# A change to a kernel

A Trainium2 kernel in raw Bass. Each change is traced through the code before it is run; then its result is given, and at the end why.

## The inputs

From the reference program:

~~~python
kernel_name = 'mk_seq_preln_d1_jaxref_r8_eccf03'
_drawn_inputs = setup_inputs
def setup_inputs(seed: int=0):
    np.random.seed(seed)
    _w = jnp.asarray
    def _L0_attn_setup():
        import jax, jax.numpy as jnp
        import numpy as np
        BATCH, SEQ, HIDDEN = (2, 512, 512)
        HEADS, HEAD_DIM, BLOCK = (32, 128, 32)
        LAYER_IDX, N_LAYERS = (1, 32)
        EPS = 1e-05
        def _decays():
            base = 1.0 / 2.0 ** (8.0 / HEADS)
            exponent = jnp.arange(HEADS, dtype=jnp.float32) + 1.0
            factor = 1.0 - LAYER_IDX / (N_LAYERS - 1 + 1e-05) + 1e-05
            slope = (base ** exponent * factor)[:, None, None]
            r = jnp.arange(BLOCK, dtype=jnp.float32) + 1.0
            q_decay = jnp.exp(-slope * r[:, None])
            k_decay = jnp.exp(-slope * (BLOCK - r)[:, None])
            diff = r[:, None] - r[None, :]
            diag = slope[None] * diff[None, None]
            diag = jnp.where(diag >= 0, -diag, -jnp.inf)
            diag_decay = jnp.exp(diag)
            block_decay = jnp.exp(-slope * BLOCK)
            return (q_decay, k_decay, diag_decay, block_decay)
        key = jax.random.key(seed)
        ks = jax.random.split(key, 5)
        s = 0.02
        return {'hidden_states': jax.random.normal(ks[0], (BATCH, SEQ, HIDDEN), jnp.float32), 'qkv_w': jax.random.normal(ks[1], (3 * HEADS * HEAD_DIM, HIDDEN), jnp.float32) * s, 'out_w': jax.random.normal(ks[2], (HIDDEN, HEADS * HEAD_DIM), jnp.float32) * s, 'gate_w': jax.random.normal(ks[3], (HEADS * HEAD_DIM, HIDDEN), jnp.float32) * s, 'norm_w': jnp.ones((HEADS * HEAD_DIM,), jnp.float32)}
    _L0_attn_in = _L0_attn_setup()
    def _L0_ffn_setup():
        import jax, jax.numpy as jnp
        import numpy as np
        TOP_K = 2
        key = jax.random.key(seed)
        k0, k1, k2 = jax.random.split(key, 3)
        B, S, D, H, E = (4, 256, 512, 512, 8)
        sc = 1.0 / np.sqrt(D).astype(np.float32)
        x = jax.random.normal(k0, (B, S, D), dtype=jnp.float32)
        W_gate = jax.random.normal(k1, (D, E), dtype=jnp.float32) * sc
        b_gate = jnp.zeros((E,), dtype=jnp.float32)
        W_e = jax.random.normal(k2, (E, D, H), dtype=jnp.float32) * sc
        b_e = jnp.zeros((E, H), dtype=jnp.float32)
        return {'x': x, 'W_gate': W_gate, 'b_gate': b_gate, 'W_e': W_e, 'b_e': b_e}
    _L0_ffn_in = _L0_ffn_setup()
    _d = {'L0_attn_hidden_states': _L0_attn_in['hidden_states'], 'L0_attn_qkv_w': _L0_attn_in['qkv_w'], 'L0_attn_out_w': _L0_attn_in['out_w'], 'L0_attn_gate_w': _L0_attn_in['gate_w'], 'L0_attn_norm_w': _L0_attn_in['norm_w'], 'L0_ffn_W_gate': _L0_ffn_in['W_gate'], 'L0_ffn_b_gate': _L0_ffn_in['b_gate'], 'L0_ffn_W_e': _L0_ffn_in['W_e'], 'L0_ffn_b_e': _L0_ffn_in['b_e']}
    _x0 = _d['L0_attn_hidden_states']
    _d['L0_attn_hidden_states'] = jax.random.normal(jax.random.fold_in(jax.random.key(seed), 1), (1, 1024, 512), dtype=_x0.dtype)
    del _x0
    return _d
def setup_inputs(seed=0):
    import zlib
    import numpy as np
    out = dict(_drawn_inputs(seed))
    spreads = {'L0_attn_norm_w': (1.0, 0.2), 'L0_ffn_b_gate': (0.0, 0.1), 'L0_ffn_b_e': (0.0, 0.1)}
    factors = {}
    for name, (base, spread) in spreads.items():
        noise = np.random.default_rng([zlib.crc32(name.encode()), seed]).standard_normal(out[name].shape)
        drawn = base * np.exp(spread * noise) if base else spread * noise
        out[name] = jnp.asarray(drawn.astype(out[name].dtype))
    for name, factor in factors.items():
        out[name] = (out[name] * factor).astype(out[name].dtype)
    return out
~~~

## The kernel

This version passes the check below. Parts that the changes do not touch are left out, as marked.

~~~python
from contextlib import ExitStack
import numpy as np
import concourse.bass as bass
from concourse import mybir
from concourse.alu_op_type import AluOpType as ALU
F32 = mybir.dt.float32
F32R = mybir.dt.float32r
BF16 = mybir.dt.bfloat16
I32 = mybir.dt.int32
ACT = mybir.ActivationFunctionType
AX_X = mybir.AxisListType.X
P = 128
TOKENS, HID = 1024, 512
HEADS, HD = 32, 128
EXPERTS, TOP_K = 8, 2
EPS = 1e-5
TILES = TOKENS // P
HC = HID // P
HALF = TOKENS // 2
WCOLS = 3 * HD + 2 * HD
V0 = 3 * HD
BANKS = 6
ORDER = [("q", 0), ("k", 0), ("q", 1), ("k", 1), ("g", 0), ("g", 1)]
COL = {"q": 0, "k": HD, "g": 2 * HD}
PIECES = BANKS * HC // TILES
MASK, QD, KD, BD, NW = 0, HD, 2 * HD, 2 * HD + 1, 2 * HD + 2
CCOLS = 2 * HD + 3
KVN = TILES - 1
LAST = HEADS + 2
FIRST = 4
ROW = HID + 4
IDC = HID
SLOT_TILES = (TOP_K * TOKENS + EXPERTS * (P - 1)) // P
AREA = TOKENS
DUMMY = EXPERTS * AREA // P
TRI = 0
KTH = TRI + EXPERTS * EXPERTS
FULL = KTH + TOP_K
SLOT = FULL + EXPERTS
ENDS = SLOT + SLOT_TILES
BASE = ENDS + EXPERTS * EXPERTS
UPPER = BASE + EXPERTS
RCOLS = UPPER + P
class Phase:
    def __init__(self, base, reg=None):
        self.base, self.reg, self.half = base, reg, base % 2
    def times(self, n, plus=0):
        c = n * self.base + plus
        return c if self.reg is None else self.reg * (2 * n) + c
    def pair(self, n, plus=0):
        c = n * (self.base // 2) + plus
        return c if self.reg is None else self.reg * n + c
    def flags(self):
        if self.reg is not None:
            return True, True, self.half == 1, True
        g = self.base
        return 1 <= g <= HEADS, g < HEADS, self.half == 1 and 3 <= g < HEADS, g >= 2
def need(eng, semaphore, value):
    if not isinstance(value, int) or value > 0:
        eng.wait_ge(semaphore, value)
def layer(nc, x, weights, experts, head_consts, w_gate, b_gate, b_exp, route_consts, out):
    with ExitStack() as ctx:
        def sb(name, shape, dt=F32):
            return ctx.enter_context(nc.sbuf_tensor(name, shape, dt))
        def here():
            return (nc.sbuf_base + 31) // 32 * 32
        def over(name, shape, place, dt=F32):
            return nc.alloc_sbuf_tensor_at(name, shape, dt, offset=place)
        def psum(name):
            return ctx.enter_context(nc.psum_tensor(name, [P, 512], F32))
        def sem(name):
            return ctx.enter_context(nc.semaphore(name))
        early = here()
# ... lines 74 to 81 left out
        qT1, kT1, gT1, qdT1 = (sb(n, [P, TOKENS]) for n in ("qT1", "kT1", "gT1", "qdT1"))
        at_rows = here()
        raw1 = sb("raw1", [P, HC, WCOLS])
        at_hi1 = here()
        wh1 = sb("wh1", [P, HC, WCOLS], F32R)
        at_lo1 = here()
        wl1 = sb("wl1", [P, HC, WCOLS], F32R)
        at_hi0 = here()
        gh = [sb(f"gh{j}", [P, TOKENS], F32R) for j in range(2)]
        at_lo0 = here()
        gl = [sb(f"gl{j}", [P, TOKENS], F32R) for j in range(2)]
        at_turned = here()
        v = sb("v", [P, TILES, 2 * HD])
        raw, wh, wl = [raw0, raw1], [wh0, wh1], [wl0, wl1]
        qT, kT, gT, qdT = [qT0, qT1], [kT0, kT1], [gT0, gT1], [qdT0, qdT1]
        at_x = here()
        xs = sb("xs", [P, TILES, HID])
        yacc = sb("yacc", [P, TILES, ROW])
        cst = [sb(f"cst{j}", [P, CCOLS]) for j in range(2)]
        kn_sb = sb("kn", [P, HD])
        pm_sb = sb("pm", [P, P])
        kv = [sb(f"kv{j}", [P, HD]) for j in range(2)]
        sq = [sb(f"sq{j}", [P, HALF]) for j in range(2)]
        gt = [sb(f"gt{j}", [P, HALF]) for j in range(2)]
        sqacc = sb("sqacc", [P, TOKENS])
        ident = sb("ident", [P, P])
        ones = sb("ones", [P, 2])
        stats = sb("stats", [P, TILES, 6])
        mv = sb("mv", [P, TILES, 2])
        var = sb("var", [P, TILES])
# ... lines 112 to 117 left out
        blank = sb("blank", [P, ROW])
# ... lines 119 to 127 left out
        same = sb("same", [P, 2, EXPERTS, EXPERTS])
        rank = sb("rank", [P, 2, EXPERTS])
        pick = sb("pick", [P, 2, TOP_K, EXPERTS])
        spots = sb("spots", [P, 2, TOP_K])
        slots = sb("slots", [P, TILES, TOP_K], I32)
        full = sb("full", [P, EXPERTS, EXPERTS])
        count = sb("count", [P, EXPERTS])
        ends = sb("ends", [P, EXPERTS])
        past = sb("past", [P, SLOT_TILES, EXPERTS])
        which = sb("which", [P, SLOT_TILES])
        start = sb("start", [P, SLOT_TILES])
        slot_expert = sb("slot_expert", [P, SLOT_TILES], I32)
        slot_tile = sb("slot_tile", [P, SLOT_TILES], I32)
        we = over("we", [P, EXPERTS, HC * HID], early)
        gxh, gxl = ([over(f"{n}{j}", [P, HC, P], at_split + (2 * j + k) * 4 * HC * P, F32R) for j in range(2)]
                    for k, n in enumerate(("gxh", "gxl")))
        be = over("be", [P, EXPERTS, HID], at_bias)
        rows = [over(f"rows{j}", [P, ROW], at_rows + 4 * (HID + 8) * j) for j in range(4)]
        weh = [over(f"weh{j}", [P, HC, HID], at, F32R) for j, at in enumerate((at_hi0, at_hi1, at_x))]
        wel = [over(f"wel{j}", [P, HC, HID], at, F32R)
               for j, at in enumerate((at_lo0, at_lo1, at_x + 4 * HC * HID))]
        xT = [over(f"xT{j}", [P, HC, P], at_turned + 4 * HC * P * j) for j in range(2)]
        z, relu = gt, sq
        ps_proj = [psum(f"ps_proj{j}") for j in range(2)]
        ps_vo = psum("ps_vo")
        ps_t = psum("ps_t")
        ps_s = psum("ps_s")
        ps_kv = psum("ps_kv")
        ps_o = [psum(f"ps_o{j}") for j in range(2)]
        ps_out = [ps_vo, ps_proj[0], ps_proj[1], ps_kv]
        ps_lg = [ps_s, ps_kv]
        slots_at = nc.dram_tensor("slots_at", (DUMMY + 1, P, ROW), F32).ap()
        slot_rows = slots_at.rearrange("n p c -> (n p) c")
        x_in = [sem(f"x_in{t}") for t in range(TILES)]
        raw_in = [sem(f"raw_in{j}") for j in range(2)]
        cst_in = [sem(f"cst_in{j}") for j in range(2)]
        small_in = sem("small_in")
        blank_made = sem("blank_made")
        ids_made = sem("ids_made")
        blanked = sem("blanked")
        we_in = sem("we_in")
        be_in = sem("be_in")
        out_sent = sem("out_sent")
        ident_made = sem("ident_made")
        zeroed = sem("zeroed")
        yacc_zeroed = sem("yacc_zeroed")
# ... lines 174 to 202 left out
        x2_ready = sem("x2_ready")
# ... lines 204 to 211 left out
        slot_ready = sem("slot_ready")
        scattered = sem("scattered")
        total_done = sem("total_done")
        plan_ready = sem("plan_ready")
        rows_in = [sem(f"rows_in{j}") for j in range(4)]
        gt_turned = sem("gt_turned")
        gxh_ready = sem("gxh_ready")
        gxl_ready = sem("gxl_ready")
        weh_ready = sem("weh_ready")
        wel_ready = sem("wel_ready")
        wel_rest = sem("wel_rest")
        f_done = sem("f_done")
        z_ready = sem("z_ready")
        relu_ready = sem("relu_ready")
        f_added = sem("f_added")
        step = sem("step")
        block = ctx.enter_context(nc.Block())
        G1 = TILES // 2
        G2 = 2
        GROUPS = TILES // G2
        WLAST = LAST // 2
        TAIL = (HEADS - 1) * TILES
        PAIRED = (HEADS // 2 - 1) * TILES
        PRE = 2
        ps_y = [ps_vo, ps_proj[0], ps_proj[1]]
        def chunk_buffers(project, s):
            if project or s % 2 == 0 or s > 4:
                return ps_t, ps_s, kn_sb, pm_sb
            return ps_proj[0], ps_proj[1], kT[0][:, 0:HD], kT[0][:, HD:HD + P]
        def loop(engine):
            return nc.Fori(0, (HEADS - FIRST) // 2, engines=[engine], hint_back_edge=True)
        @block.sync
        def _(sp):
            for t in range(G1):
                sp.dma_start(xs[:, t, :], x[t * P:(t + 1) * P, :]).then_inc(x_in[t], 16)
            sp.dma_start(raw[0][:, :, :], weights[0]).then_inc(raw_in[0], 16)
            for t in range(G1, TILES):
                sp.dma_start(xs[:, t, :], x[t * P:(t + 1) * P, :]).then_inc(x_in[t], 16)
            sp.dma_start(raw[1][:, :, :], weights[1]).then_inc(raw_in[1], 16)
            sp.dma_start(bg[:, :], b_gate.broadcast_to([P, EXPERTS])).then_inc(small_in, 16)
            sp.dma_start(rc[:, :], route_consts).then_inc(small_in, 16)
            sp.dma_start(wg[:, :, :], w_gate).then_inc(small_in, 16)
            sp.wait_ge(blank_made, 2)
            def phase(g):
                attend, project, goes_out, before = g.flags()
                j = g.half
                if project:
                    if before:
                        need(sp, gl_ready, g.times(2, -2))
                    sp.dma_start(cst[j][:, :], head_consts[g.times(1)]).then_inc(cst_in[j], 16)
                    need(sp, w_lo[j], g.pair(HC, HC))
                    sp.dma_start(raw[j][:, :, :], weights[g.times(1, 2)]).then_inc(raw_in[j], 16)
                    for k in range(2):
                        sp.dma_start(slots_at[g.times(2, k)], blank[:, :]).then_inc(blanked, 16)
            for g in range(FIRST):
                phase(Phase(g))
            with loop(mybir.EngineType.SP) as r:
                phase(Phase(FIRST, r))
                phase(Phase(FIRST + 1, r))
            sp.dma_start(slots_at[DUMMY], blank[:, :]).then_inc(blanked, 16)
            sp.wait_ge(w_lo[0], HC * WLAST)
            sp.wait_ge(proj_done, BANKS * HEADS)
            sp.wait_ge(v_done, TILES * HEADS // 2)
            sp.wait_ge(s_done, TAIL)
            sp.wait_ge(qd_ready, 2 * (HEADS - 1))
            for e in range(EXPERTS):
                sp.dma_start(we[:, e, :], experts[e]).then_inc(we_in, 16)
            sp.wait_ge(s_done, TILES * HEADS)
            sp.wait_ge(o_done, 2 * HEADS)
            sp.wait_ge(gt_ready, 2 * HEADS)
            sp.dma_start(be[:, :, :].rearrange("p e h -> p (e h)"),
                         b_exp.broadcast_to([P, EXPERTS * HID])).then_inc(be_in, 16)
            for t in range(TILES):
                sp.wait_ge(x2_ready, t + 1)
                sp.dma_start(out[t * P:(t + 1) * P, :], xs[:, t, :]).then_inc(out_sent, 16)
            sp.wait_ge(plan_ready, 2)
            sp.wait_ge(scattered, 16 * TILES * TOP_K)
            for n in range(SLOT_TILES):
                at = nc.sync.value_load(slot_tile[0:1, n:n + 1], min_val=0, max_val=DUMMY)
                if n >= 4:
                    sp.wait_ge(f_added, 16 * (n - 3))
                sp.dma_start(rows[n % 4][:, :], slots_at[at]).then_inc(rows_in[n % 4], 16)
            sp.wait_ge(out_sent, 16 * TILES)
        @block.gpsimd
        def _(pool):
            nc.gpsimd.memset(ident[:, :], 0.0).then_inc(ident_made, 1)
            pool.wait_ge(ident_made, 1)
            nc.gpsimd.affine_select(out=ident[:, :], in_=ident[:, :], compare_op=ALU.not_equal, fill=1.0,
                                    base=0, pattern=[[-1, P]], channel_multiplier=1).then_inc(ident_made, 1)
            nc.gpsimd.memset(ones[:, :], 1.0).then_inc(zeroed, 1)
            nc.gpsimd.memset(sqacc[:, :], 0.0).then_inc(zeroed, 1)
            nc.gpsimd.memset(blank[:, :], 0.0).then_inc(blank_made, 1)
            pool.wait_ge(blank_made, 1)
            nc.gpsimd.iota(blank[:, IDC:IDC + 1].bitcast(I32), [[0, 1]], base=TOKENS,
                           channel_multiplier=1).then_inc(blank_made, 1)
            for c in range(HC):
                pool.wait_ge(w_hi[0], c + 1)
                nc.gpsimd.tensor_tensor(wl[0][:, c, :], raw[0][:, c, :], wh[0][:, c, :].bitcast(F32),
                                        ALU.subtract).then_inc(w_lo[0], 1)
            pool.wait_ge(zeroed, 2)
            pool.wait_ge(xt_done, TILES)
            nc.gpsimd.memset(yacc[:, :, :], 0.0).then_inc(yacc_zeroed, 1)
            pool.wait_ge(yacc_zeroed, 1)
            nc.gpsimd.iota(yacc[:, :, IDC].bitcast(I32), [[P, TILES]], base=0,
                           channel_multiplier=1).then_inc(ids_made, 1)
            pool.wait_ge(small_in, 3 * 16)
            nc.gpsimd.tensor_copy(upper[:, :], rc[:, UPPER:UPPER + P]).then_inc(bits_ready, 1)
            nc.gpsimd.tensor_copy(base[:, :], rc[:, BASE:BASE + EXPERTS]).then_inc(bits_ready, 1)
            nc.gpsimd.memset(every[:, :], 1.0).then_inc(bits_ready, 1)
            def add_squares(g, head, k):
                pool.wait_ge(sq_ready, g.times(2, 2 * head + k + 1))
                need(pool, sq_added, g.times(2, 2 * head + k))
                cols = slice(k * HALF, (k + 1) * HALF)
                nc.gpsimd.tensor_tensor(sqacc[:, cols], sqacc[:, cols], sq[k][:, :], ALU.add).then_inc(sq_added, 1)
            def phase(g):
                attend, project, goes_out, before = g.flags()
                j = g.half
                if before:
                    add_squares(g, -2, 1)
                if project:
                    pool.wait_ge(cst_in[j], g.pair(16, 16))
                    for k in range(2):
                        pool.wait_ge(proj_ready, g.times(BANKS, 2 * k + 1))
                        cols = slice(k * HALF, (k + 1) * HALF)
                        nc.gpsimd.tensor_tensor(
                            qdT[j][:, cols].rearrange("p (c i) -> p c i", i=P),
                            qT[j][:, cols].rearrange("p (c i) -> p c i", i=P),
                            cst[j][:, QD:QD + P].unsqueeze(1).broadcast_to([P, HALF // P, P]),
                            ALU.mult).then_inc(qd_ready, 1)
                if attend:
                    add_squares(g, -1, 0)
            for g in range(FIRST):
                phase(Phase(g))
            with loop(mybir.EngineType.Pool) as r:
                phase(Phase(FIRST, r))
                phase(Phase(FIRST + 1, r))
            for g in (HEADS, HEADS + 1):
                phase(Phase(g))
            for t in range(G1, TILES):
                pool.wait_ge(y_scaled, t - G1 + 1)
                nc.gpsimd.tensor_tensor(xs[:, t, :], xs[:, t, :], yacc[:, t, 0:HID], ALU.add).then_inc(y_based, 1)
            pool.wait_ge(ids_made, 1)
            pool.wait_ge(blanked, 16 * (DUMMY + 1))
            for t in range(TILES):
                pool.wait_ge(xn_ready, TILES + t + 1)
                pool.wait_ge(slot_ready, t // G2 + 1)
                for k in range(TOP_K):
                    nc.gpsimd.indirect_dma_start(
                        slot_rows, bass.IndirectOffsetOnAxis(ap=slots[:, t, k:k + 1], axis=0),
                        yacc[:, t, :], None).then_inc(scattered, 16)
            def rest_lo(n):
                e = nc.gpsimd.value_load(slot_expert[0:1, n:n + 1], min_val=0, max_val=EXPERTS - 1)
                pool.wait_ge(weh_ready, 2 * n + 2)
                if n >= 3:
                    pool.wait_ge(f_done, n - 2)
                nc.gpsimd.tensor_tensor(wel[n % 3][:, HC - 1, :], we[:, e, (HC - 1) * HID:HC * HID],
                                        weh[n % 3][:, HC - 1, :].bitcast(F32), ALU.subtract).then_inc(wel_rest, 1)
            pool.wait_ge(plan_ready, 2)
            rest_lo(0)
            rest_lo(1)
            for n in range(SLOT_TILES):
                if n + 2 < SLOT_TILES:
                    rest_lo(n + 2)
                pool.wait_ge(relu_ready, n + 1)
                pool.wait_ge(rows_in[n % 4], 16 * (n // 4 + 1))
                if n == 0:
                    pool.wait_ge(out_sent, 16 * TILES)
                else:
                    pool.wait_ge(f_added, 16 * n)
                nc.gpsimd.indirect_dma_start(
                    out, bass.IndirectOffsetOnAxis(ap=rows[n % 4][:, IDC:IDC + 1].bitcast(I32), axis=0),
                    relu[n % 2][:, :], None, compute_op=ALU.add).then_inc(f_added, 16)
            pool.wait_ge(f_added, 16 * SLOT_TILES)
        @block.scalar
        def _(act):
            def roots(cols, count):
                act.wait_ge(var_ready, count)
                nc.scalar.activation(root[:, cols], var[:, cols], ACT.Sqrt).then_inc(root_ready, 1)
            def x_hi(n):
                t = n % TILES
                act.wait_ge(xt_done, n + 1)
                nc.scalar.activation(xh[:, :, t * P:(t + 1) * P],
                                     ps_o[n % 2][:, :].rearrange("p (c i) -> p c i", i=P),
                                     ACT.Copy).then_inc(xh_ready, 1)
            def w_hi_chunk(j, c, cols=WCOLS):
                nc.scalar.activation(wh[j][:, c, 0:cols], raw[j][:, c, 0:cols], ACT.Copy).then_inc(w_hi[j], 1)
# ... lines 398 to 401 left out
                def squares(head, k):
                    act.wait_ge(o_done, g.times(2, 2 * head + k + 1))
                    need(act, sq_added, g.times(2, 2 * head + k - 1))
                    nc.scalar.activation(sq[k][:, :], ps_o[k][:, :], ACT.Square).then_inc(sq_ready, 1)
                def gated_hi(head, k):
                    m = (j + head) % 2
                    act.wait_ge(gt_ready, g.times(2, 2 * head + k + 1))
                    nc.scalar.activation(gh[m][:, k * HALF:(k + 1) * HALF], gt[k][:, :], ACT.Copy,
                                         scale=cst[m][:, NW:NW + 1]).then_inc(gh_ready, 1)
# ... lines 411 to 480 left out
            def scale_y(t):
                act.wait_ge(rs_ready, 2)
                nc.scalar.activation(yacc[:, t, 0:HID], yacc[:, t, 0:HID], ACT.Copy,
                                     scale=rs[:, t:t + 1]).then_inc(y_scaled, 1)
            def x2_root(m):
                roots(slice(m * G2, (m + 1) * G2), PRE + 2 + m + (m > 0))
            def x2_norm(m):
                act.wait_ge(norm_ready, m + 1)
                for t in range(m * G2, (m + 1) * G2):
                    nc.scalar.activation(yacc[:, t, 0:HID], xs[:, t, :], ACT.Identity, bias=negm[:, t:t + 1],
                                         scale=rstd[:, t:t + 1]).then_inc(xn_ready, 1)
            def turned(t):
                act.wait_ge(xt_done, TILES + t + 1)
                if t >= 2:
                    act.wait_ge(logit_done, t - 1)
                nc.scalar.activation(xT[t % 2][:, :, :], ps_o[t % 2][:, :].rearrange("p (c i) -> p c i", i=P),
                                     ACT.Copy).then_inc(xT_ready, 1)
            def expert_hi(n):
                e = nc.scalar.value_load(slot_expert[0:1, n:n + 1], min_val=0, max_val=EXPERTS - 1)
                if n >= 3:
                    act.wait_ge(f_done, n - 2)
                if n == 2:
                    act.wait_ge(out_sent, 16 * TILES)
                for k in range(2):
                    cols = slice(k * 2 * HID, (k + 1) * 2 * HID)
                    nc.scalar.activation(weh[n % 3][:, 2 * k:2 * k + 2, :].rearrange("p c h -> p (c h)"),
                                         we[:, e, cols], ACT.Copy).then_inc(weh_ready, 1)
            def gathered_hi(n):
                act.wait_ge(gt_turned, n + 1)
                if n >= 2:
                    act.wait_ge(f_done, n - 1)
                nc.scalar.activation(gxh[n % 2][:, :, :], ps_o[n % 2][:, :].rearrange("p (c i) -> p c i", i=P),
                                     ACT.Copy).then_inc(gxh_ready, 1)
            def weigh(n):
                act.wait_ge(z_ready, n + 1)
                if n >= 2:
                    act.wait_ge(f_added, 16 * (n - 1))
                nc.scalar.activation(relu[n % 2][:, :], z[n % 2][:, :], ACT.Relu,
                                     scale=1.0 / TOP_K).then_inc(relu_ready, 1)
            x2_root(0)
            roots(slice(G1, TILES), PRE + 3)
            x2_norm(0)
            turned(0)
            turned(1)
            scale_y(G1)
            scale_y(G1 + 1)
            x2_root(1)
            x2_norm(1)
            turned(2)
# ... lines 530 to 532 left out
            for m in range(2, GROUPS):
# ... lines 534 to 536 left out
                turned(2 * m + 1)
            act.wait_ge(plan_ready, 2)
            act.wait_ge(we_in, 16 * EXPERTS)
            act.wait_ge(y_done, PAIRED + TILES)
# ... lines 541 to 550 left out
        def _(dve):
            links = [0]
            def link(ins):
                links[0] += 1
                ins.then_inc(step, 1)
                dve.wait_ge(step, links[0])
            def inverse_root(cols, count, dst):
                dve.wait_ge(root_ready, count)
                link(nc.vector.reciprocal(inv[:, cols], root[:, cols]))
                link(nc.vector.tensor_tensor(tmp[:, cols], inv[:, cols], inv[:, cols], ALU.mult))
                link(nc.vector.tensor_tensor(tmp[:, cols], tmp[:, cols], var[:, cols], ALU.mult))
                link(nc.vector.tensor_scalar(tmp[:, cols], tmp[:, cols], -0.5, 1.5, ALU.mult, ALU.add))
                link(nc.vector.tensor_tensor(dst[:, cols], inv[:, cols], tmp[:, cols], ALU.mult))
            def norm_stats(t):
                link(nc.vector.bn_stats(stats[:, t, :], xs[:, t, :]))
                link(nc.vector.bn_aggr(mv[:, t, :], stats[:, t, :]))
            def variances(cols):
                nc.vector.tensor_scalar(var[:, cols], mv[:, cols, 1], EPS, None, ALU.add).then_inc(var_ready, 1)
            def normalise(cols, count):
                inverse_root(cols, count, rstd)
                for t in range(cols.start, cols.stop):
                    nc.vector.tensor_scalar(yacc[:, t, 0:HID], xs[:, t, :], mv[:, t, 0:1], rstd[:, t:t + 1],
                                            ALU.subtract, ALU.mult).then_inc(xn_ready, 1)
            def x_lo(n):
                t = n % TILES
                dve.wait_ge(xh_ready, n + 1)
                cols = slice(t * P, (t + 1) * P)
                nc.vector.tensor_tensor(xl[:, :, cols], ps_o[n % 2][:, :].rearrange("p (c i) -> p c i", i=P),
                                        xh[:, :, cols].bitcast(F32), ALU.subtract).then_inc(xl_ready, 1)
            def w_lo_chunk(j, c, count, cols=WCOLS):
                dve.wait_ge(w_hi[j], count)
                nc.vector.tensor_tensor(wl[j][:, c, 0:cols], raw[j][:, c, 0:cols],
                                        wh[j][:, c, 0:cols].bitcast(F32), ALU.subtract).then_inc(w_lo[j], 1)
            def phase(g):
                attend, project, goes_out, before = g.flags()
                j = g.half
                prev = 1 - j
                def gated(head, k):
                    m = (j + head) % 2
                    dve.wait_ge(sq_ready, g.times(2, 2 * head + k + 1))
                    dve.wait_ge(proj_ready, g.times(BANKS, BANKS * head + 5 + k))
                    nc.vector.scalar_tensor_tensor(gt[k][:, :], gT[m][:, k * HALF:(k + 1) * HALF], 1.0,
                                                   ps_o[k][:, :], ALU.add, ALU.mult).then_inc(gt_ready, 1)
                def gated_lo(head, k):
                    m = (j + head) % 2
                    cols = slice(k * HALF, (k + 1) * HALF)
                    dve.wait_ge(gh_ready, g.times(2, 2 * head + k + 1))
                    nc.vector.scalar_tensor_tensor(gl[m][:, cols], gt[k][:, :], cst[m][:, NW:NW + 1],
                                                   gh[m][:, cols].bitcast(F32),
                                                   ALU.mult, ALU.subtract).then_inc(gl_ready, 1)
                def add_y(t):
                    if g.reg is None and g.base == 3 and t == 0:
                        dve.wait_ge(yacc_zeroed, 1)
                    dve.wait_ge(y_done, g.pair(TILES, t + 1 - TILES))
                    nc.vector.tensor_tensor(yacc[:, t, 0:HID], yacc[:, t, 0:HID], ps_vo[:, :], ALU.add).then_inc(y_added, 1)
                for s in range(TILES):
                    if attend:
                        if s == 0:
                            dve.wait_ge(cst_in[prev], g.pair(16, 16 * j))
                        dve.wait_ge(s_done, g.times(TILES, s + 1 - TILES))
                        _, pss, _, pm = chunk_buffers(project, s)
                        nc.vector.tensor_tensor(pm[:, :], pss[:, 0:P], cst[prev][:, MASK:MASK + P],
                                                ALU.mult).then_inc(pm_ready, 1)
                    if goes_out and s >= 1:
                        add_y(s - 1)
                    if before and s == 0:
                        gated(-2, 1)
                    if attend and s == 4:
                        gated(-1, 0)
                    if before and s == 1:
                        gated_lo(-2, 1)
                    if attend and s == 5:
                        gated_lo(-1, 0)
                    if attend and s < KVN:
                        dve.wait_ge(kv_done, g.times(KVN, s + 1 - KVN))
                        if s == 0:
                            nc.vector.tensor_copy(kv[1][:, :], ps_kv[:, 0:HD]).then_inc(kv_ready, 1)
                        else:
                            dve.wait_ge(kv_ready, g.times(KVN, s - KVN))
                            nc.vector.scalar_tensor_tensor(kv[(s + 1) % 2][:, :], kv[s % 2][:, :],
                                                           cst[prev][:, BD:BD + 1], ps_kv[:, 0:HD],
                                                           ALU.mult, ALU.add).then_inc(kv_ready, 1)
                    if g.reg is None and g.base == HEADS and s == 1:
                        dve.wait_ge(w_hi[1], HC * (WLAST - 1) + 1)
                        nc.vector.tensor_tensor(wl[1][:, :, V0:], raw[1][:, :, V0:], wh[1][:, :, V0:].bitcast(F32),
                                                ALU.subtract).then_inc(w_lo[1], 1)
                    elif s % 2 == 1 and (g.reg is not None or g.base + 1 < HEADS):
                        c = s // 2
                        w_lo_chunk(prev, c, g.pair(HC, c + 1 + HC * j))
                if goes_out:
                    add_y(TILES - 1)
# ... lines 642 to 660 left out
            def rms(k):
                cols = slice(k * G1, (k + 1) * G1)
                dve.wait_ge(rms_done, k + 1)
                nc.vector.tensor_scalar(var[:, cols], ps_o[k][:, 0:2 * G1:2], 1.0 / (HEADS * HD), EPS,
                                        ALU.mult, ALU.add).then_inc(var_ready, 1)
                inverse_root(cols, PRE + 1 + 2 * k, rs)
                nc.vector.tensor_scalar(rs[:, cols], rs[:, cols], 0.5, None, ALU.mult).then_inc(rs_ready, 1)
                dve.wait_ge(rs_ready, k + 1)
            def x2(t):
                dve.wait_ge(y_done, PAIRED + t + 1)
                if t >= G1:
                    dve.wait_ge(y_based, t - G1 + 1)
                nc.vector.scalar_tensor_tensor(xs[:, t, :], ps_y[t % 3][:, :], rs[:, t:t + 1], xs[:, t, :],
                                               ALU.mult, ALU.add).then_inc(x2_ready, 1)
                dve.wait_ge(x2_ready, t + 1)
            def group_x2(m):
                for t in range(m * G2, (m + 1) * G2):
                    x2(t)
                    norm_stats(t)
                variances(slice(m * G2, (m + 1) * G2))
            def group_norm(m):
                cols = slice(m * G2, (m + 1) * G2)
                inverse_root(cols, PRE + 2 + m + (m > 0), rstd)
                nc.vector.scalar_tensor_tensor(negm[:, cols], mv[:, cols, 0], -1.0, rstd[:, cols],
                                               ALU.mult, ALU.mult).then_inc(norm_ready, 1)
# ... lines 686 to 705 left out
            def place(m):
                pairs = [P, G2, TOP_K, EXPERTS]
                dve.wait_ge(place_done, G2 * (m + 1))
                spot = ps_t[:, 0:G2 * EXPERTS].rearrange("p (t e) -> p t e", t=G2).unsqueeze(2).broadcast_to(pairs)
                link(nc.vector.tensor_tensor(pick[:, :, :, :], pick[:, :, :, :], spot, ALU.mult))
                link(nc.vector.tensor_reduce(spots[:, :, :], pick[:, :, :, :], AX_X, ALU.add))
                nc.vector.tensor_copy(slots[:, m * G2:(m + 1) * G2, :], spots[:, :, :]).then_inc(slot_ready, 1)
            def plan():
                grid = [P, EXPERTS, EXPERTS]
# ... lines 715 to 718 left out
                upto = rc[:, ENDS:ENDS + EXPERTS * EXPERTS].rearrange("p (a b) -> p a b", a=EXPERTS)
                link(nc.vector.tensor_tensor(full[:, :, :], upto, count[:, :].unsqueeze(1).broadcast_to(grid), ALU.mult))
                link(nc.vector.tensor_reduce(ends[:, :], full[:, :, :], AX_X, ALU.add))
                wide = [P, SLOT_TILES, EXPERTS]
                numbers = rc[:, SLOT:SLOT + SLOT_TILES]
                link(nc.vector.tensor_tensor(past[:, :, :], ends[:, :].unsqueeze(1).broadcast_to(wide),
                                             numbers.unsqueeze(2).broadcast_to(wide), ALU.is_le))
                link(nc.vector.tensor_reduce(which[:, :], past[:, :, :], AX_X, ALU.add))
                nc.vector.tensor_scalar(slot_expert[:, :], which[:, :], float(EXPERTS - 1), None,
                                        ALU.min).then_inc(plan_ready, 1)
                link(nc.vector.tensor_tensor(past[:, :, :], past[:, :, :], count[:, :].unsqueeze(1).broadcast_to(wide), ALU.mult))
                link(nc.vector.tensor_reduce(start[:, :], past[:, :, :], AX_X, ALU.add))
                link(nc.vector.scalar_tensor_tensor(which[:, :], which[:, :], float(AREA // P), numbers, ALU.mult, ALU.add))
                link(nc.vector.tensor_tensor(start[:, :], which[:, :], start[:, :], ALU.subtract))
                nc.vector.tensor_scalar(slot_tile[:, :], start[:, :], float(DUMMY), None, ALU.min).then_inc(plan_ready, 1)
            def expert_lo(n):
                e = nc.vector.value_load(slot_expert[0:1, n:n + 1], min_val=0, max_val=EXPERTS - 1)
                if n >= 3:
                    dve.wait_ge(f_done, n - 2)
                for c0, c1 in ((0, 2), (2, 3)):
                    dve.wait_ge(weh_ready, 2 * n + 1 + c0 // 2)
                    nc.vector.tensor_tensor(wel[n % 3][:, c0:c1, :].rearrange("p c h -> p (c h)"),
                                            we[:, e, c0 * HID:c1 * HID],
                                            weh[n % 3][:, c0:c1, :].rearrange("p c h -> p (c h)").bitcast(F32),
                                            ALU.subtract).then_inc(wel_ready, 1)
                return e
            def gathered_lo(n):
                dve.wait_ge(gxh_ready, n + 1)
                if n >= 2:
                    dve.wait_ge(f_done, n - 1)
                nc.vector.tensor_tensor(gxl[n % 2][:, :, :], ps_o[n % 2][:, :].rearrange("p (c i) -> p c i", i=P),
                                        gxh[n % 2][:, :, :].bitcast(F32), ALU.subtract).then_inc(gxl_ready, 1)
            def add_bias(n, e):
                dve.wait_ge(f_done, n + 1)
                if n >= 2:
                    dve.wait_ge(relu_ready, n - 1)
                nc.vector.tensor_tensor(z[n % 2][:, :], ps_out[n % 4][:, :], be[:, e, :], ALU.add).then_inc(z_ready, 1)
            phase(Phase(HEADS))
            rms(0)
# ... lines 758 to 775 left out
            plan()
            dve.wait_ge(plan_ready, 2)
            dve.wait_ge(we_in, 16 * EXPERTS)
            dve.wait_ge(be_in, 16)
            held = [expert_lo(0), expert_lo(1)]
            gathered_lo(0)
            for n in range(SLOT_TILES):
                if n + 2 < SLOT_TILES:
                    held.append(expert_lo(n + 2))
                if n + 1 < SLOT_TILES:
                    gathered_lo(n + 1)
                add_bias(n, held[n])
        @block.tensor
        def _(pe):
            def three(ps, stat, mov, first, last):
                nc.tensor.matmul(ps, stat[0], mov[1], start=first, stop=False)
                nc.tensor.matmul(ps, stat[0], mov[0], start=False, stop=False)
                return nc.tensor.matmul(ps, stat[1], mov[0], start=False, stop=last)
            def transpose_x(n):
                t = n % TILES
                pe.wait_ge(xn_ready, n + 1)
                if n >= 2:
                    pe.wait_ge(xl_ready, n - 1)
                for c in range(HC):
                    last = nc.tensor.transpose(ps_o[n % 2][:, c * P:(c + 1) * P],
                                               yacc[:, t, c * P:(c + 1) * P], ident[:, :])
                last.then_inc(xt_done, 1)
            def phase(g):
# ... lines 804 to 806 left out
                def scores(s):
                    pst, pss = chunk_buffers(True, s)[0:2]
                    cols = slice(s * P, (s + 1) * P)
                    used = s - TILES
                    need(pe, kn_ready, g.times(TILES, used))
                    nc.tensor.transpose(pst[:, 0:HD], kT[prev][:, cols], ident[:, :]).then_inc(t_done, 1)
                    need(pe, pm_ready, g.times(TILES, used))
                    nc.tensor.matmul(pss[:, 0:P], kT[prev][:, cols], qT[prev][:, cols],
                                     start=True, stop=True).then_inc(s_done, 1)
                for s in range(TILES):
# ... lines 817 to 825 left out
                    if project:
                        for n in range(PIECES * s, PIECES * (s + 1)):
                            b, c = n // HC, n % HC
                            what, th = ORDER[b]
                            if g.reg is None and g.base == 0 and c == 0 and b in (0, 2):
                                pe.wait_ge(xl_ready, G1 if b == 0 else TILES)
                            if b == 0:
                                pe.wait_ge(w_lo[j], g.pair(HC, c + 1))
# ... lines 834 to 927 left out
            def base_tile(t):
                if t == 0:
                    pe.wait_ge(y_added, PAIRED)
                if t == 1:
                    pe.wait_ge(kn_ready, TAIL + 4)
                if t == 2:
                    pe.wait_ge(pm_ready, TAIL + 4)
                if t >= 3:
                    pe.wait_ge(x2_ready, t - 2)
                nc.tensor.matmul(ps_y[t % 3][:, :], ident[:, :], yacc[:, t, 0:HID], start=True, stop=False)
            def out_tile(t):
# ... lines 939 to 942 left out
                if t >= G1:
                    pe.wait_ge(x2_ready, t - 2)
                tile = slice(t * P, (t + 1) * P)
                w = slice(V0, V0 + 2 * HD)
# ... lines 947 to 952 left out
            def rms(k):
                pe.wait_ge(zeroed, 2)
                pe.wait_ge(gt_ready, 2 * HEADS - 1 + k)
                pe.wait_ge(sq_added, 2 * HEADS - 1 + k)
                for i in range(G1):
                    t = k * G1 + i
                    last = nc.tensor.matmul(ps_o[k][:, 2 * i:2 * i + 2], sqacc[:, t * P:(t + 1) * P], ones[:, :],
                                            start=True, stop=True)
                last.then_inc(rms_done, 1)
            def turn_x2(t):
                pe.wait_ge(xn_ready, TILES + t + 1)
                if t < 2:
                    pe.wait_ge(rs_ready, t + 1)
                else:
                    pe.wait_ge(xT_ready, t - 1)
                for c in range(HC):
                    last = nc.tensor.transpose(ps_o[t % 2][:, c * P:(c + 1) * P],
                                               yacc[:, t, c * P:(c + 1) * P], ident[:, :])
                last.then_inc(xt_done, 1)
# ... lines 972 to 999 left out
            def totals():
                pe.wait_ge(sel_ready, GROUPS)
                for u in range(TILES):
                    last = nc.tensor.matmul(ps_s[:, 0:EXPERTS], every[:, :], sel[:, u, :],
                                            start=u == 0, stop=u == TILES - 1)
                last.then_inc(total_done, 1)
            def turn_rows(n):
                pe.wait_ge(rows_in[n % 4], 16 * (n // 4 + 1))
                if n >= 2:
                    pe.wait_ge(gxl_ready, n - 1)
                else:
                    pe.wait_ge(xT_ready, TILES)
                for c in range(HC):
                    last = nc.tensor.transpose(ps_o[n % 2][:, c * P:(c + 1) * P],
                                               rows[n % 4][:, c * P:(c + 1) * P], ident[:, :])
                last.then_inc(gt_turned, 1)
            def expert_tile(n):
                pe.wait_ge(gxl_ready, n + 1)
                if n == 0:
                    pe.wait_ge(x2_ready, TILES)
                    pe.wait_ge(sel_ready, GROUPS)
                if n >= 4:
                    pe.wait_ge(z_ready, n - 3)
                for c in range(HC):
                    if c in (0, 2):
                        pe.wait_ge(wel_ready, 2 * n + 1 + c // 2)
                    if c == HC - 1:
                        pe.wait_ge(wel_rest, n + 1)
# ... lines 1028 to 1101 left out
def route_constants():
    c = np.zeros((P, RCOLS), np.float32)
    c[:, TRI:KTH] = np.tril(np.ones((EXPERTS, EXPERTS)), -1).reshape(-1)
    c[:, KTH:FULL] = np.arange(TOP_K)
    c[:, FULL:SLOT] = P * np.arange(EXPERTS)
    c[:, SLOT:ENDS] = np.arange(SLOT_TILES)
    c[:, ENDS:BASE] = np.tril(np.ones((EXPERTS, EXPERTS))).reshape(-1)
    c[0, BASE:UPPER] = AREA * np.arange(EXPERTS)
    c[:, UPPER:] = np.triu(np.ones((P, P)), 1)
    return c
def kernel(**inputs):
# ... lines 1113 to 1116 left out
    def transposed(w):
        return w.T.reshape(HC, P, -1).transpose(1, 0, 2)
# ... lines 1119 to 1122 left out
    for g in range(LAST):
# ... lines 1124 to 1130 left out
        if g % 2 == 1 and g >= 3:
            for m in range(2):
                h = g - 3 + m
                w = out_w[:, h * HD:(h + 1) * HD].T
                weights[g, :, 2 * m:2 * m + 2, V0:V0 + 2 * HD] = w.reshape(HD, 2, 2 * HD)
    experts = a["ffn_W_e"].reshape(EXPERTS, HC, P, HID).transpose(0, 2, 1, 3).reshape(EXPERTS, P, HC * HID)
    w_gate = a["ffn_W_gate"].reshape(HC, P, EXPERTS).transpose(1, 0, 2)
    norm_w = a["attn_norm_w"].reshape(HEADS, HD, 1)
    consts = np.concatenate([head_constants(), norm_w], axis=2)
    arrays = {
        "x": x, "weights": weights, "experts": experts, "head_consts": consts,
        "w_gate": w_gate, "b_gate": a["ffn_b_gate"].reshape(1, EXPERTS),
        "b_exp": a["ffn_b_e"].reshape(1, EXPERTS * HID),
        "route_consts": route_constants(),
    }
    arrays = {k: np.ascontiguousarray(val) for k, val in arrays.items()}
    nc = bacc.Bacc("TRN2", target_bir_lowering=False, num_devices=1)
    aps = [nc.dram_tensor(k, val.shape, F32, kind="ExternalInput").ap() for k, val in arrays.items()]
    out = nc.dram_tensor("out", (TOKENS + P, HID), F32, kind="ExternalOutput").ap()
    layer(nc, *aps, out)
    r = run_bass_kernel_spmd(nc, [arrays], core_ids=[0])
    return r.results[0]["out"][0:TOKENS].reshape(1, TOKENS, HID)
~~~

## The check

Each version is built for the chip and then run in the instruction-level simulator with its race detector on. The run must end, and the outputs must be finite and agree with the reference within bounds. A version can fail by a data race, a semaphore race, a deadlock, NaN or inf, wrong values, a read of memory that it has not written, or a refusal by the build. The simulator fills memory that was never written with NaN and refuses most reads of bytes that still belong to an earlier tile.

## Change 1, to the kernel above

~~~diff
--- before.py
+++ after.py
@@ -33,6 +33,7 @@
 SLOT_TILES = (TOP_K * TOKENS + EXPERTS * (P - 1)) // P
 AREA = TOKENS
 DUMMY = EXPERTS * AREA // P
+DUMMIES = SLOT_TILES - TOP_K * TOKENS // P
 TRI = 0
 KTH = TRI + EXPERTS * EXPERTS
 FULL = KTH + TOP_K
@@ -94,8 +95,8 @@
         v = sb("v", [P, TILES, 2 * HD])
         raw, wh, wl = [raw0, raw1], [wh0, wh1], [wl0, wl1]
         qT, kT, gT, qdT = [qT0, qT1], [kT0, kT1], [gT0, gT1], [qdT0, qdT1]
-        at_x = here()
         xs = sb("xs", [P, TILES, HID])
+        at_turn = here()
         yacc = sb("yacc", [P, TILES, ROW])
         cst = [sb(f"cst{j}", [P, CCOLS]) for j in range(2)]
         kn_sb = sb("kn", [P, HD])
@@ -143,11 +144,12 @@
                     for k, n in enumerate(("gxh", "gxl")))
         be = over("be", [P, EXPERTS, HID], at_bias)
         rows = [over(f"rows{j}", [P, ROW], at_rows + 4 * (HID + 8) * j) for j in range(4)]
-        weh = [over(f"weh{j}", [P, HC, HID], at, F32R) for j, at in enumerate((at_hi0, at_hi1, at_x))]
+        weh = [over(f"weh{j}", [P, HC, HID], at, F32R) for j, at in enumerate((at_hi0, at_hi1, at_turn))]
         wel = [over(f"wel{j}", [P, HC, HID], at, F32R)
-               for j, at in enumerate((at_lo0, at_lo1, at_x + 4 * HC * HID))]
+               for j, at in enumerate((at_lo0, at_lo1, at_turn + 4 * HC * HID))]
         xT = [over(f"xT{j}", [P, HC, P], at_turned + 4 * HC * P * j) for j in range(2)]
         z, relu = gt, sq
+        both = [over(f"both{t}", [P, TOP_K, ROW], early + 4 * TOP_K * (HID + 8) * t) for t in range(TILES)]
         ps_proj = [psum(f"ps_proj{j}") for j in range(2)]
         ps_vo = psum("ps_vo")
         ps_t = psum("ps_t")
@@ -156,7 +158,7 @@
         ps_o = [psum(f"ps_o{j}") for j in range(2)]
         ps_out = [ps_vo, ps_proj[0], ps_proj[1], ps_kv]
         ps_lg = [ps_s, ps_kv]
-        slots_at = nc.dram_tensor("slots_at", (DUMMY + 1, P, ROW), F32).ap()
+        slots_at = nc.dram_tensor("slots_at", (DUMMY + DUMMIES, P, ROW), F32).ap()
         slot_rows = slots_at.rearrange("n p c -> (n p) c")
         x_in = [sem(f"x_in{t}") for t in range(TILES)]
         raw_in = [sem(f"raw_in{j}") for j in range(2)]
@@ -224,6 +226,8 @@
         z_ready = sem("z_ready")
         relu_ready = sem("relu_ready")
         f_added = sem("f_added")
+        y_sent = [sem(f"y_sent{j}") for j in range(2)]
+        both_in = [sem(f"both_in{t}") for t in range(TILES)]
         step = sem("step")
         block = ctx.enter_context(nc.Block())
         G1 = TILES // 2
@@ -268,7 +272,8 @@
             with loop(mybir.EngineType.SP) as r:
                 phase(Phase(FIRST, r))
                 phase(Phase(FIRST + 1, r))
-            sp.dma_start(slots_at[DUMMY], blank[:, :]).then_inc(blanked, 16)
+            for k in range(DUMMIES):
+                sp.dma_start(slots_at[DUMMY + k], blank[:, :]).then_inc(blanked, 16)
             sp.wait_ge(w_lo[0], HC * WLAST)
             sp.wait_ge(proj_done, BANKS * HEADS)
             sp.wait_ge(v_done, TILES * HEADS // 2)
@@ -281,16 +286,24 @@
             sp.wait_ge(gt_ready, 2 * HEADS)
             sp.dma_start(be[:, :, :].rearrange("p e h -> p (e h)"),
                          b_exp.broadcast_to([P, EXPERTS * HID])).then_inc(be_in, 16)
-            for t in range(TILES):
-                sp.wait_ge(x2_ready, t + 1)
-                sp.dma_start(out[t * P:(t + 1) * P, :], xs[:, t, :]).then_inc(out_sent, 16)
             sp.wait_ge(plan_ready, 2)
             sp.wait_ge(scattered, 16 * TILES * TOP_K)
+            places = []
+            def fetch(n):
+                places.append(nc.sync.value_load(slot_tile[0:1, n:n + 1], min_val=0, max_val=DUMMY + DUMMIES - 1))
+                if n >= 4:
+                    sp.wait_ge(gt_turned, n - 3)
+                sp.dma_start(rows[n % 4][:, 0:HID], slots_at[places[n]][:, 0:HID]).then_inc(rows_in[n % 4], 16)
+            for n in range(4):
+                fetch(n)
             for n in range(SLOT_TILES):
-                at = nc.sync.value_load(slot_tile[0:1, n:n + 1], min_val=0, max_val=DUMMY)
-                if n >= 4:
-                    sp.wait_ge(f_added, 16 * (n - 3))
-                sp.dma_start(rows[n % 4][:, :], slots_at[at]).then_inc(rows_in[n % 4], 16)
+                sp.wait_ge(relu_ready, n + 1)
+                sp.dma_start(slots_at[places[n]][:, 0:HID], relu[n % 2][:, :]).then_inc(y_sent[n % 2], 16)
+                if n + 4 < SLOT_TILES:
+                    fetch(n + 4)
+            for t in range(TILES):
+                sp.wait_ge(f_added, TOP_K * (t + 1))
+                sp.dma_start(out[t * P:(t + 1) * P, :], xs[:, t, :]).then_inc(out_sent, 16)
             sp.wait_ge(out_sent, 16 * TILES)
         @block.gpsimd
         def _(pool):
@@ -351,7 +364,7 @@
                 pool.wait_ge(y_scaled, t - G1 + 1)
                 nc.gpsimd.tensor_tensor(xs[:, t, :], xs[:, t, :], yacc[:, t, 0:HID], ALU.add).then_inc(y_based, 1)
             pool.wait_ge(ids_made, 1)
-            pool.wait_ge(blanked, 16 * (DUMMY + 1))
+            pool.wait_ge(blanked, 16 * (DUMMY + DUMMIES))
             for t in range(TILES):
                 pool.wait_ge(xn_ready, TILES + t + 1)
                 pool.wait_ge(slot_ready, t // G2 + 1)
@@ -372,16 +385,14 @@
             for n in range(SLOT_TILES):
                 if n + 2 < SLOT_TILES:
                     rest_lo(n + 2)
-                pool.wait_ge(relu_ready, n + 1)
-                pool.wait_ge(rows_in[n % 4], 16 * (n // 4 + 1))
-                if n == 0:
-                    pool.wait_ge(out_sent, 16 * TILES)
-                else:
-                    pool.wait_ge(f_added, 16 * n)
-                nc.gpsimd.indirect_dma_start(
-                    out, bass.IndirectOffsetOnAxis(ap=rows[n % 4][:, IDC:IDC + 1].bitcast(I32), axis=0),
-                    relu[n % 2][:, :], None, compute_op=ALU.add).then_inc(f_added, 16)
-            pool.wait_ge(f_added, 16 * SLOT_TILES)
+            for k in range(2):
+                pool.wait_ge(y_sent[k], 16 * ((SLOT_TILES + 1 - k) // 2))
+            pool.wait_ge(wel_ready, 2 * SLOT_TILES)
+            for t in range(TILES):
+                for k in range(TOP_K):
+                    nc.gpsimd.indirect_dma_start(
+                        both[t][:, k, :], None, slot_rows,
+                        bass.IndirectOffsetOnAxis(ap=slots[:, t, k:k + 1], axis=0)).then_inc(both_in[t], 16)
         @block.scalar
         def _(act):
             def roots(cols, count):
@@ -500,7 +511,7 @@
                 if n >= 3:
                     act.wait_ge(f_done, n - 2)
                 if n == 2:
-                    act.wait_ge(out_sent, 16 * TILES)
+                    act.wait_ge(scattered, 16 * TILES * TOP_K)
                 for k in range(2):
                     cols = slice(k * 2 * HID, (k + 1) * 2 * HID)
                     nc.scalar.activation(weh[n % 3][:, 2 * k:2 * k + 2, :].rearrange("p c h -> p (c h)"),
@@ -514,7 +525,7 @@
             def weigh(n):
                 act.wait_ge(z_ready, n + 1)
                 if n >= 2:
-                    act.wait_ge(f_added, 16 * (n - 1))
+                    act.wait_ge(y_sent[n % 2], 16 * (n // 2))
                 nc.scalar.activation(relu[n % 2][:, :], z[n % 2][:, :], ACT.Relu,
                                      scale=1.0 / TOP_K).then_inc(relu_ready, 1)
             x2_root(0)
@@ -729,8 +740,7 @@
                 link(nc.vector.tensor_tensor(past[:, :, :], past[:, :, :], count[:, :].unsqueeze(1).broadcast_to(wide), ALU.mult))
                 link(nc.vector.tensor_reduce(start[:, :], past[:, :, :], AX_X, ALU.add))
                 link(nc.vector.scalar_tensor_tensor(which[:, :], which[:, :], float(AREA // P), numbers, ALU.mult, ALU.add))
-                link(nc.vector.tensor_tensor(start[:, :], which[:, :], start[:, :], ALU.subtract))
-                nc.vector.tensor_scalar(slot_tile[:, :], start[:, :], float(DUMMY), None, ALU.min).then_inc(plan_ready, 1)
+                nc.vector.tensor_tensor(slot_tile[:, :], which[:, :], start[:, :], ALU.subtract).then_inc(plan_ready, 1)
             def expert_lo(n):
                 e = nc.vector.value_load(slot_expert[0:1, n:n + 1], min_val=0, max_val=EXPERTS - 1)
                 if n >= 3:
@@ -785,6 +795,12 @@
                 if n + 1 < SLOT_TILES:
                     gathered_lo(n + 1)
                 add_bias(n, held[n])
+            for t in range(TILES):
+                dve.wait_ge(both_in[t], 16 * TOP_K)
+                for k in range(TOP_K):
+                    if k:
+                        dve.wait_ge(f_added, TOP_K * t + k)
+                    nc.vector.tensor_tensor(xs[:, t, :], xs[:, t, :], both[t][:, k, 0:HID], ALU.add).then_inc(f_added, 1)
         @block.tensor
         def _(pe):
             def three(ps, stat, mov, first, last):
@@ -1146,7 +1162,7 @@
     arrays = {k: np.ascontiguousarray(val) for k, val in arrays.items()}
     nc = bacc.Bacc("TRN2", target_bir_lowering=False, num_devices=1)
     aps = [nc.dram_tensor(k, val.shape, F32, kind="ExternalInput").ap() for k, val in arrays.items()]
-    out = nc.dram_tensor("out", (TOKENS + P, HID), F32, kind="ExternalOutput").ap()
+    out = nc.dram_tensor("out", (TOKENS, HID), F32, kind="ExternalOutput").ap()
     layer(nc, *aps, out)
     r = run_bass_kernel_spmd(nc, [arrays], core_ids=[0])
-    return r.results[0]["out"][0:TOKENS].reshape(1, TOKENS, HID)
+    return r.results[0]["out"].reshape(1, TOKENS, HID)
~~~

### Trace

1. The diff, hunk by hunk.
- `DUMMIES = SLOT_TILES - TOP_K * TOKENS // P` is new.
- `at_x` goes; `at_turn = here()` comes after `xs`. `weh[2]` and `wel[2]` move there.
- `both[t]`, [P, 2, 516], is laid from `early`.
- `slots_at` grows to `DUMMY + DUMMIES` tiles; ten semaphores come (`y_sent` 2, `both_in` 8).
- SP: more blanks; `out` writes move to the end; `fetch` splits off; `relu` is written back to `slots_at`.
- Pool: the accumulating scatter into `out` goes; 16 gathers into `both` come.
- ScalarE: `expert_hi(2)` waits on `scattered`; `weigh` waits on `y_sent`.
- VectorE: the `min` goes from `slot_tile`; a tail adds `both` into `xs`.
- `out` shrinks to 1024 rows.

2. Constants. SLOT_TILES = (2048 + 1016)//128 = 23, DUMMY = 64, DUMMIES = 23 - 16 = 7, so `slots_at` has 71 tiles. Blank DMAs: 32 projecting heads times 2 gives 64, plus 7, equal to the Pool wait `16 * (DUMMY + DUMMIES)` = 1136.

3. Can `slot_tile` leave 0..70? It is `which * 8 + number - start`. For a real tile of expert e this is 8e + n - tiles before e. Past all experts `which` is 8 and `start` is the total T of tiles, so the value is 64 + n - T. T is at least 16 because 2048 rows need 16 tiles, and n is at most 22, giving at most 70. With T = 23 no dummy is used. Different n give different tiles, which matters now that tiles are written back. The declared maximum is `DUMMY + DUMMIES - 1` = 70.

4. The new `tensor_tensor` writes the I32 `slot_tile` straight from fp32 `which` and `start`. Both inputs come from `link(...)` instructions, each followed by a wait on `step`, so no same-engine stale read. The values are small whole numbers. `plan_ready` still reaches 2.

5. Placement of `weh[2]`/`wel[2]`. Each is 4 * 4 * 512 = 8192 bytes; together 16384. `yacc` is 8 * 516 * 4 = 16512 bytes from `at_turn`, so `cst` is not touched and `xs` is now kept whole.

6. Who still reads `yacc` when `weh[2]` is written? The scatter DMAs read `yacc[:, t, :]`; ScalarE waits `scattered` >= 256, which is all 16 DMAs times 16, a full total. The PE transposes of `turn_x2` read it; ScalarE's `turned(t)` waits `xt_done` up to 16 before the expert part. `base_tile` reads precede `x2_ready` and so the overwriting `x2_norm`. Pool's adds into `xs` are waited for by VectorE's `x2` on `y_based`, and `x2_norm` lies behind that through `norm_ready`. VectorE writes `wel[2]` after `weh_ready` >= 5, and Pool's `rest_lo(2)` after `weh_ready` >= 6, both behind ScalarE's wait. Ordered.

7. Does that wait form a cycle? Pool scatters need `xn_ready` 16 and `slot_ready` 4, from work that precedes `plan()` on VectorE and `x2_norm` on ScalarE. Neither needs `weh[2]`. No cycle.

8. SP loop. `fetch(0..3)` run first, after `plan_ready` 2 and `scattered` 256. n = 0: waits `relu_ready` 1, writes `relu[0]`, then `fetch(4)` waits `gt_turned` 1, already implied. n = 10: `relu_ready` 11, then `fetch(14)` waits `gt_turned` 11, so `rows[2]` of tile 10 has been transposed. n = 18: `fetch(22)` waits `gt_turned` 19. n = 19..22 fetch nothing. Rows through n + 3 are requested before relu n is needed, so a PE that turns one tile ahead is not starved. The order inside PE's driving loop is left out, but `ps_o` has two slots and `turn_rows(n)` waits `gxl_ready` n - 1.

9. Is `rows_in[n % 4]` still a sound semaphore? `fetch(n)` is issued after `gt_turned` n - 3, and PE's transpose of n - 4 came after its wait on the earlier 16. So two increments never overlap on it. Pool's former read of column IDC is gone, so loading only `[:, 0:HID]` is enough: `turn_rows` reads columns 0..511.

10. Did the removed `x2_ready` waits protect `rows` (over `raw1`)? The readers of `raw1` are ScalarE's high parts and VectorE's low parts. VectorE reached `plan()` after its `wl[1]` subtraction, itself after `w_hi[1]`; `plan_ready` therefore covers them.

11. `relu` reuse. `weigh(2)` waits `y_sent[0]` >= 16, `weigh(3)` `y_sent[1]` >= 16, `weigh(22)` `y_sent[0]` >= 176, i.e. tiles 0..20. The DMA of tile n on `y_sent[n % 2]` is issued only after `relu_ready` n + 1, hence after the prior count was waited for. The Trainium skill's DMA page warns that two flying DMAs on one semaphore can fill each other's count; here the chain prevents it. Pool's last waits: 16 * 12 = 192 for even tiles, 16 * 11 = 176 for odd. Both are exact totals.

12. DRAM hazards. The write-back to tile `places[n]` follows the fetch of that tile through `rows_in`, `gt_turned`, matmul, `z_ready`, `relu_ready`. Later fetches hit other tiles by step 3. Blanks and scatters finished before: Pool waits 1136 on `blanked`, then SP waits on `scattered`. Pool's gathers follow every `y_sent`.

13. `both` over `we`. The stride is 4 * 2 * 520 = 4160, each buffer 4128 bytes; the end is at most 33280 of the 65536 bytes of `we`. Is `we` dead? VectorE's reads: Pool waits `wel_ready` >= 46 = 2 * 23. ScalarE's reads: VectorE waited `weh_ready` up to 2n + 2 before its last subtraction. Pool's own reads: `expert_tile(22)` waited `wel_rest` 23, and `y_sent` lies behind it. All ordered.

14. Gather contents. The offset list `slots[:, t, k:k+1]` is I32, its own buffer, written once. Source `slot_rows` has rows of 516, destination [P, 516]; the whole row is taken, so the row multiplier is right. Columns 0..511 hold `relu` with scale 1/2; 512..515 come from the scattered `yacc` rows, written by memset and iota. Indirect DMA issued from Pool is legal.

15. VectorE tail. t = 0: `both_in[0]` >= 32, both gathers; k = 0 makes `f_added` 1; k = 1 waits 1, then 2. t = 3: waits 7 after k = 0 has reached 7. t = 7 ends at 16. SP waits 2(t + 1), then stores `xs[:, t, :]`. `f_added` has one kind of increment now; printed waits of multiples of 16 in SP, Pool and `weigh` are all removed. ScalarE's reads of `xs` in `x2_norm` precede `xn_ready`, thus `scattered` and all this. The sum is x2 plus two halves, as the accumulate gave.

16. `out` rows 0..1023 are all written and `out_sent` is awaited at 128. Dummy ids at TOKENS no longer address `out`, so the smaller tensor suffices. Registers: SP holds about five loaded `places` at once; nothing printed shows a limit being reached.

17. Weighing. No fault is found. The riskiest new access is the gather into `both` over `we`, closed by `pool.wait_ge(wel_ready, 2 * SLOT_TILES)` with the full `y_sent` totals; next is `weh[2]` over `yacc`, closed by `act.wait_ge(scattered, 16 * TILES * TOP_K)`. Remaining doubt lies in left-out lines and register allocation. The forecast is a pass.

Verdict before the run: it passes the check (chance of passing: 87 in 100).

### Result

The version passed the check. It also gave the right result on a Trainium2 chip.

## Why change 1 passed

A near version failed with a data race:

~~~text
RaceCondition: Single-core race (core 0)
WRITE(y_at) without proper synchronization with prior op WRITE(y_at) that updates y_sent0 to 176, but this WRITE only waited on y_sent0 >= 160. Both are SDMA packets (numbered per (queue, engine) ring, over the whole run, in the order their producers registered them): prior is packets on HWDGE queue of SP (qSPDynamicHW) engines 0,1,2,3,4,5,6,7,8,9,10,11,12,13,14,15 (#194 on engine 0); current is packets on HWDGE queue of SP (qSPDynamicHW) engines 0,1,2,3,4,5,6,7,8,9,10,11,12,13,14,15 (#195 on engine 0): same ring (engine 0), but no packet from #194 up to (not including) #195 carries DMB or WB, [cut]
[cut]
~~~

From that version to this one (the hunks that bear on the fault; 5 others are left out):

~~~diff
--- before.py
+++ after.py
@@ -34,4 +34,5 @@
 AREA = TOKENS
 DUMMY = EXPERTS * AREA // P
+DUMMIES = SLOT_TILES - TOP_K * TOKENS // P
 TRI = 0
 KTH = TRI + EXPERTS * EXPERTS
@@ -158,8 +159,6 @@
         ps_out = [ps_vo, ps_proj[0], ps_proj[1], ps_kv]
         ps_lg = [ps_s, ps_kv]
-        slots_at = nc.dram_tensor("slots_at", (DUMMY + 1, P, ROW), F32).ap()
+        slots_at = nc.dram_tensor("slots_at", (DUMMY + DUMMIES, P, ROW), F32).ap()
         slot_rows = slots_at.rearrange("n p c -> (n p) c")
-        y_at = nc.dram_tensor("y_at", (DUMMY + 1, P, HID), F32).ap()
-        y_rows = y_at.rearrange("n p c -> (n p) c")
         x_in = [sem(f"x_in{t}") for t in range(TILES)]
         raw_in = [sem(f"raw_in{j}") for j in range(2)]
@@ -291,5 +291,5 @@
             places = []
             def fetch(n):
-                places.append(nc.sync.value_load(slot_tile[0:1, n:n + 1], min_val=0, max_val=DUMMY))
+                places.append(nc.sync.value_load(slot_tile[0:1, n:n + 1], min_val=0, max_val=DUMMY + DUMMIES - 1))
                 if n >= 4:
                     sp.wait_ge(gt_turned, n - 3)
@@ -299,5 +299,5 @@
             for n in range(SLOT_TILES):
                 sp.wait_ge(relu_ready, n + 1)
-                sp.dma_start(y_at[places[n]], relu[n % 2][:, :]).then_inc(y_sent[n % 2], 16)
+                sp.dma_start(slots_at[places[n]][:, 0:HID], relu[n % 2][:, :]).then_inc(y_sent[n % 2], 16)
                 if n + 4 < SLOT_TILES:
                     fetch(n + 4)
@@ -741,6 +741,5 @@
                 link(nc.vector.tensor_reduce(start[:, :], past[:, :, :], AX_X, ALU.add))
                 link(nc.vector.scalar_tensor_tensor(which[:, :], which[:, :], float(AREA // P), numbers, ALU.mult, ALU.add))
-                link(nc.vector.tensor_tensor(start[:, :], which[:, :], start[:, :], ALU.subtract))
-                nc.vector.tensor_scalar(slot_tile[:, :], start[:, :], float(DUMMY), None, ALU.min).then_inc(plan_ready, 1)
+                nc.vector.tensor_tensor(slot_tile[:, :], which[:, :], start[:, :], ALU.subtract).then_inc(plan_ready, 1)
             def expert_lo(n):
                 e = nc.vector.value_load(slot_expert[0:1, n:n + 1], min_val=0, max_val=EXPERTS - 1)
~~~

The place most likely to break is the write-back `sp.dma_start(slots_at[places[n]][:, 0:HID], relu[n % 2][:, :])`. Neighbouring stores of opposite parity have no wait on each other's completion, so they must hit different tiles.

In the near version the `min` with `float(DUMMY)` sent every surplus slot tile to tile 64 of `y_at`. The first `WRITE` updates `y_sent0` to 176, which is 11 even tiles, so it is n = 20. The second is likely n = 21. Its `relu_ready` wait stands behind `weigh(20)`, which waited `y_sent[0]` >= 160, while `weigh(21)` waited only on `y_sent[1]`. Packets #194 and #195 fit, since no fetch follows n = 18. The message requires the wait or a barrier. The Trainium skill's DMA page agrees that one ring does not order two DMAs' writes.

Here `slot_tile` is `which - start` without the clamp. A surplus n gets 64 + n - T, with T at least 16, so at most 70. `DUMMIES` = 23 - 16 = 7 provides tiles 64 to 70, and the stores never share one.

The kernel before the change clamped too, but through the clamped index it only read the shared dummy tile, and its adds into `out` were chained by `pool.wait_ge(f_added, 16 * n)`. Whether the near race harms a chip: not run; no gather fetches a dummy row.

The trace in hindsight. The forecast was right. Step 3 decided it: "Different n give different tiles, which matters now that tiles are written back", with the range 64 to 70, and step 12 used it for the DRAM order. Step 16 is false in "SP holds about five loaded `places` at once": after `fetch(n + 4)` the values still needed are n + 1 to n + 4, four. Step 3 rests on left-out lines of `plan` (that `count` holds tiles per expert), and steps 6 and 8 partly on left-out lines of ScalarE and PE. The result settles for this input the doubts on register allocation and left-out lines, in the simulator and, for a right result, on the chip.

To carry over. When a buffer that was only read through a clamped runtime index starts to be written through it, check that no two DMAs without a completion wait between them can get the same index, the padding entries included.
